# A change to a kernel

A Trainium2 kernel in raw Bass. Each change is traced through the code before it is run; then its result is given, and at the end why.

## The inputs

From the reference program:

~~~python
kernel_name = 'mk_xattn_seq_d4_seqx_r8_95a095'
~~~

The reference program's inputs, by name, type and shape:

~~~text
x: float32 [8, 128, 256]
ctx_2048: float32 [8, 128, 256]
mask_BxS2_bf1: bool [8, 128]
mask_BxS2_ik0: int32 [8, 128]
mask_1x1xSxS2_fc1: float32 [1, 1, 128, 128]
mask_Bx1xSxS2_ff1: float32 [8, 1, 128, 128]
L0_xattn_ln1_w: float32 [256]
L0_xattn_ln1_b: float32 [256]
L0_xattn_q_w: float32 [256, 256]
L0_xattn_q_b: float32 [256]
L0_xattn_k_w: float32 [256, 256]
L0_xattn_k_b: float32 [256]
L0_xattn_v_w: float32 [256, 256]
L0_xattn_v_b: float32 [256]
L0_xattn_cproj_w: float32 [256, 256]
L0_xattn_cproj_b: float32 [256]
L0_xattn_ln2_w: float32 [256]
L0_xattn_ln2_b: float32 [256]
L0_xattn_fc_w: float32 [256, 1024]
L0_xattn_fc_b: float32 [1024]
L0_xattn_proj_w: float32 [1024, 256]
L0_xattn_proj_b: float32 [256]
L1_xattn_q_w: float32 [256, 256]
L1_xattn_q_b: float32 [256]
L1_xattn_kv_w: float32 [256, 512]
L1_xattn_kv_b: float32 [512]
L1_xattn_out_w: float32 [256, 256]
L1_xattn_out_b: float32 [256]
L1_xattn_postnorm_w: float32 [256]
L1_xattn_mlp_w1: float32 [256, 1024]
L1_xattn_mlp_b1: float32 [1024]
L1_xattn_mlp_w2: float32 [1024, 256]
L1_xattn_mlp_b2: float32 [256]
L2_xattn_ln1_scale: float32 [256]
L2_xattn_ln1_offset: float32 [256]
L2_xattn_wq1: float32 [256, 2048]
L2_xattn_bq1: float32 [2048]
L2_xattn_wk1: float32 [256, 2048]
L2_xattn_bk1: float32 [2048]
L2_xattn_wv1: float32 [256, 2048]
L2_xattn_bv1: float32 [2048]
L2_xattn_wo1: float32 [2048, 256]
L2_xattn_bo1: float32 [256]
L2_xattn_bias_k1: float32 [1, 1, 16, 128]
L2_xattn_bias_v1: float32 [1, 1, 16, 128]
L2_xattn_ln2_scale: float32 [256]
L2_xattn_ln2_offset: float32 [256]
L2_xattn_wq2: float32 [256, 2048]
L2_xattn_bq2: float32 [2048]
L2_xattn_wk2: float32 [256, 2048]
L2_xattn_bk2: float32 [2048]
L2_xattn_wv2: float32 [256, 2048]
L2_xattn_bv2: float32 [2048]
L2_xattn_wo2: float32 [2048, 256]
L2_xattn_bo2: float32 [256]
L2_xattn_bias_k2: float32 [1, 1, 16, 128]
L2_xattn_bias_v2: float32 [1, 1, 16, 128]
L2_xattn_ln_mlp_scale: float32 [256]
L2_xattn_ln_mlp_offset: float32 [256]
L2_xattn_w_fc1: float32 [256, 1024]
L2_xattn_b_fc1: float32 [1024]
L2_xattn_w_fc2: float32 [1024, 256]
L2_xattn_b_fc2: float32 [256]
L3_xattn_ln1_s: float32 [256]
L3_xattn_ln1_b: float32 [256]
L3_xattn_w_qkv: float32 [256, 768]
L3_xattn_b_qkv: float32 [768]
L3_xattn_w_ao: float32 [256, 256]
L3_xattn_b_ao: float32 [256]
L3_xattn_ln2_s: float32 [256]
L3_xattn_ln2_b: float32 [256]
L3_xattn_w_q: float32 [256, 256]
L3_xattn_b_q: float32 [256]
L3_xattn_w_kv: float32 [256, 512]
L3_xattn_b_kv: float32 [512]
L3_xattn_w_co: float32 [256, 256]
L3_xattn_b_co: float32 [256]
L3_xattn_ln3_s: float32 [256]
L3_xattn_ln3_b: float32 [256]
L3_xattn_w1: float32 [256, 1024]
L3_xattn_b1: float32 [1024]
L3_xattn_w2: float32 [1024, 256]
L3_xattn_b2: float32 [256]
~~~

## The kernel

This version passes the check below. Parts that the changes do not touch are left out, as marked.

~~~python
import numpy as np
import concourse.bass as bass
from concourse import mybir
from concourse.alu_op_type import AluOpType as ALU
from contextlib import ExitStack, contextmanager
F32 = mybir.dt.float32
F32R = mybir.dt.float32r
ACT = mybir.ActivationFunctionType
AX = mybir.AxisListType
P = 128
B, S, D = 8, 128, 256
H, HD = 16, 16
HK = 128
F = 1024
G = 4
NG = B // G
NS = 2
SB = G // NS
T = SB * S
C = D // P
FC = F // P
HC = P // HD
BANK = 512
BIG = 3.4028234663852886e38
COLS = [("L0_ln1_w", 2), ("L0_ln1_b", 2), ("L0_q_b", 2), ("L0_k_b", 2), ("L0_v_b", 2), ("L0_ln2_w", 2),
# ... lines 26 to 32 left out
NCOL = sum(n for _, n in COLS)
ROWS = ["L0_cproj_b", "L0_proj_b", "L1_out_b", "L1_mlp_b2", "L2_bo1", "L2_bo2", "L2_b_fc2", "L3_b_ao", "L3_b_co",
        "L3_b2"]
WEIGHTS_A = [("L0_q_w", D, D), ("L0_k_w", D, D), ("L0_v_w", D, D), ("L0_cproj_w", D, D), ("L0_fc_w", D, F), ("L0_proj_w", F, D),
             ("L1_q_w", D, D), ("L1_k_w", D, D), ("L1_v_w", D, D), ("L1_out_w", D, D), ("L1_mlp_w1", D, F), ("L1_mlp_w2", F, D)]
WEIGHTS_C = [("L2_w_fc1", D, F), ("L2_w_fc2", F, D), ("L3_w_qkv", D, 3 * D), ("L3_w_ao", D, D), ("L3_w_q", D, D),
             ("L3_w_kv", D, 2 * D), ("L3_w_co", D, D), ("L3_w1", D, F), ("L3_w2", F, D)]
WEIGHT_COLS = sum(k // P * n for _, k, n in WEIGHTS_A)
assert WEIGHT_COLS == sum(k // P * n for _, k, n in WEIGHTS_C)
class Counter:
    def __init__(self, sem, base):
        self.sem, self.base, self.here = sem, base, 0
class Program:
    def __init__(self, nc, ctx, plan):
        self.nc, self.ctx, self.plan, self.found = nc, ctx, plan, {"seed": {}, "events": set()}
        self.engines = {"PE": nc.tensor, "ACT": nc.scalar, "DVE": nc.vector, "POOL": nc.gpsimd, "SP": nc.sync}
        self.counters, self.idle = {}, {}
        self.said = {}
        self.reached = {}
        self.turn, self.step = None, {}
        for name in ["PE", "ACT", "DVE", "POOL"] + list(plan.get("seed", {})):
            self.counter(name)
    def counter(self, name):
        if name not in self.counters:
            sem = self.ctx.enter_context(self.nc.semaphore(f"s_{name}"))
            seed = self.plan.get("seed", {}).get(name, 0)
            if seed:
                self.nc.sync.sem_inc(sem, seed)
            self.counters[name] = Counter(sem, seed)
        return self.counters[name]
    def say(self, name, instr, *events):
        c = self.counter(name)
        by = 1 if name in self.engines else 16
        instr.then_inc(c.sem, by)
        c.here += by
        for event in events:
            self.said[event] = (name, c.here, 0)
            self.found["events"].add(event)
        return instr
    def wait(self, engine, *events):
        most = {}
        for event in events:
            if event not in self.said:
                assert self.turn is None or event not in self.plan.get("events", ()), event
                continue
            name, value, back = self.said[event]
            value -= back * self.step.get(name, 0)
            most[name] = max(most.get(name, value), value)
        for name, value in most.items():
            if self.reached.get((engine, name), value - 1) >= value:
                continue
            self.reached[engine, name] = value
            c = self.counters[name]
            at = c.base + value
            if self.turn is not None and self.step.get(name, 0):
                at = self.turn * self.step[name] + at
            self.engines[engine].wait_ge(c.sem, at)
            if engine == "SP":
                self.wait_ahead(engine)
    def wait_ahead(self, engine):
        if self.turn is None:
            return
        if engine not in self.idle:
            self.idle[engine] = self.ctx.enter_context(self.nc.semaphore(f"idle_{engine}"))
        self.engines[engine].sem_inc(self.idle[engine], 1)
    def everyone(self, but=()):
        for name, c in self.counters.items():
            if name in but or not c.here:
                continue
            for engine in self.engines:
                if self.reached.get((engine, name), c.here - 1) < c.here:
                    self.engines[engine].wait_ge(c.sem, c.base + c.here)
        keep = {n for n in self.counters if n in but}
        self.said = {e: (n, v + 0, b) for e, (n, v, b) in self.said.items() if n in keep}
# ... lines 107 to 111 left out
    def loop(self, name, turns, but=()):
        self.everyone(but)
        plan = self.plan.get(name, {"step": {}, "said": {}})
        self.step = plan["step"]
        for event, (n, v) in plan["said"].items():
            self.said[event] = (n, v, 1)
        with self.nc.Fori(0, turns) as turn:
            self.turn = turn
            yield turn
        step = {n: c.here for n, c in self.counters.items() if c.here and n not in but}
        assert not self.plan or plan["step"] == step, (name, plan["step"], step)
        self.found[name] = {"step": step, "said": {e: (n, v) for e, (n, v, b) in self.said.items() if not b and n not in but}}
        for n, v in step.items():
            self.found["seed"][n] = max(self.found["seed"].get(n, 0), v)
            self.counters[n].base += (turns - 1) * v
        self.turn, self.step, self.reached = None, {}, {}
        self.said = {e: (n, v, 0) for e, (n, v, b) in self.said.items() if not b}
def staged(n, stages, at=None):
    for t in range(n + max(lag for lag, _ in stages)):
        if at and t in at:
            at[t]()
        for lag, stage in stages:
            if 0 <= t - lag < n:
                stage(t - lag)
def build(nc, ins, out, plan):
    with ExitStack() as ctx:
        p = Program(nc, ctx, plan)
        say, wait = p.say, p.wait
        pe, act, dve, pool, sp = nc.tensor, nc.scalar, nc.vector, nc.gpsimd, nc.sync
        def sb(name, shape, where=ctx, dtype=F32):
            return where.enter_context(nc.sbuf_tensor(name, shape, dtype))
        psum = ctx.enter_context(nc.psum_tensor("psum", [P, 8, BANK], F32))
        def bank(k):
            return psum[:, k, :]
        ident = sb("ident", [P, P])
        of_head = sb("of_head", [P, HC])
        cols = sb("cols", [P, NCOL])
        col_rows = sb("col_rows", [P, 2, P])
        rows = sb("rows", [P, len(ROWS), D])
        half = sb("half", [P, SB])
        weights = sb("weights", [P, WEIGHT_COLS])
        x_all = sb("x_all", [P, B, D])
        ctxT_all = sb("ctxT_all", [P, C, B * S])
        hT_all = sb("hT_all", [P, C, B * S])
        col, at = {}, 0
        for name, n in COLS:
            col[name] = cols[:, at:at + n]
            at += n
        def row(name):
            return rows[:, ROWS.index(name), :]
        for k in range(2):
            n = min(P, NCOL - k * P)
            say("dma_setup", sp.dma_start(col_rows[0:n, k, :], ins["cols"][k * P:k * P + n, :]), "cols loaded")
        w = {}
        def place_weights(table):
            at = 0
            for name, k, n in table:
                w[name] = weights[:, at:at + k // P * n].rearrange("p (c n) -> p c n", n=n)
                at += k // P * n
        pool.memset(half[:, :], -0.5)
        say("POOL", pool.memset(ident[:, :], 0.0), "ident cleared")
        say("POOL", pool.memset(of_head[:, :], 1.0), "of_head filled")
        wait("POOL", "ident cleared")
        say("POOL", pool.affine_select(out=ident[:, :], in_=ident[:, :], compare_op=ALU.not_equal, fill=1.0,
                                       base=0, pattern=[[-1, P]], channel_multiplier=1), "ident made")
        wait("POOL", "of_head filled")
        say("POOL", pool.affine_select(out=of_head[:, :], in_=of_head[:, :], compare_op=ALU.is_ge, fill=0.0, base=0,
                                       pattern=[[-HD, HC]], channel_multiplier=1), "of_head cut below")
        wait("POOL", "of_head cut below")
        say("POOL", pool.affine_select(out=of_head[:, :], in_=of_head[:, :], compare_op=ALU.is_ge, fill=0.0, base=HD - 1,
                                       pattern=[[HD, HC]], channel_multiplier=-1), "of_head made")
        wait("PE", "ident made")
        wait("PE", "cols loaded")
        for k in range(2):
            n = min(P, NCOL - k * P)
            say("PE", pe.transpose(bank(1)[:, k * P:k * P + n], col_rows[0:n, k, :], ident[0:n, 0:n]), "cols turned")
        wait("DVE", "cols turned")
        say("DVE", dve.tensor_copy(cols[:, :], bank(1)[:, 0:NCOL]), "cols made")
        wait("DVE", "cols made")
        scale16 = float(1.0 / np.sqrt(np.float32(HD)))
        scaleK = float(1.0 / np.sqrt(np.float32(HK)))
        scale_of = {"L0_q_b": scale16, "L1_q_b": 1.0 / HD, "L3_b_q": scale16, "L2_bq1": scaleK, "L2_bq2": scaleK}
        for name, scale in scale_of.items():
            dve.tensor_scalar(col[name], col[name], scale, None, ALU.mult)
        dve.tensor_scalar(col["L3_b_qkv"][:, 0:C], col["L3_b_qkv"][:, 0:C], scale16, None, ALU.mult)
        for j in "12":
            say("DVE", dve.tensor_tensor(col["L2_bk" + j], col["L2_bk" + j], col["L2_bias_k" + j], ALU.subtract), "cols made")
        lin = {"bank": 0, "engine": 0}
        def next_bank(of):
            lin["bank"] += 1
            return of[lin["bank"] % len(of)]
        def next_engine():
            lin["engine"] += 1
            return ("ACT", "DVE")[lin["engine"] % 2]
        ALL = tuple(range(8))
        UPPER = (4, 5, 6, 7)
        def affine(e, dst, src, scale, bias, *events):
            if e == "ACT":
                i = act.activation(dst, src, ACT.Identity, bias=0.0 if bias is None else bias,
                                   scale=1.0 if scale is None else scale)
            elif bias is None:
                i = dve.tensor_scalar(dst, src, 1.0 if scale is None else scale, None, ALU.mult)
            elif scale is None:
                i = dve.tensor_scalar(dst, src, bias, None, ALU.add)
            else:
                i = dve.tensor_scalar(dst, src, scale, bias, ALU.mult, ALU.add)
            say(e, i, *events)
        def norm(tag, x, batches, xn, st, rms=False):
            eps = 1e-6 if rms else 1e-5
            lo, hi = batches[0], batches[-1] + 1
            mean = st["mv"][:, lo:hi, 0]
            var = st["mv"][:, lo:hi, 1]
            wait("DVE", tag + "x ready")
            for b in batches:
                say("DVE", dve.bn_stats(st["bn"][:, 6 * b:6 * b + 6], x[:, b, :]), tag + "stats")
            wait("DVE", tag + "stats", tag + "ve read")
            p.wait_ahead("DVE")
            for b in batches:
                say("DVE", dve.bn_aggr(st["mv"][:, b, :], st["bn"][:, 6 * b:6 * b + 6]), tag + "moments")
            wait("DVE", tag + "moments")
            if rms:
                say("DVE", dve.tensor_tensor(st["ve"][:, lo:hi], mean, mean, ALU.mult), tag + "mean squared")
                wait("DVE", tag + "mean squared")
                say("DVE", dve.scalar_tensor_tensor(out=st["ve"][:, lo:hi], in0=st["ve"][:, lo:hi], scalar=eps, in1=var,
                                                    op0=ALU.add, op1=ALU.add), tag + "ve")
            else:
                say("DVE", dve.tensor_scalar(st["ve"][:, lo:hi], var, eps, None, ALU.add), tag + "ve")
            wait("POOL", tag + "ve")
            say("POOL", pool.tensor_tensor(st["rstd"][:, lo:hi], st["ve"][:, lo:hi], half[:, 0:hi - lo], ALU.pow),
                tag + "rstd", tag + "ve read")
            wait("DVE", tag + "rstd", tag + "xn turned")
            for b in batches:
                if rms:
                    i = dve.tensor_scalar(xn[:, b, :], x[:, b, :], st["rstd"][:, b:b + 1], None, ALU.mult)
                else:
                    i = dve.tensor_scalar(xn[:, b, :], x[:, b, :], st["mv"][:, b, 0:1], st["rstd"][:, b:b + 1],
                                          ALU.subtract, ALU.mult)
                say("DVE", i, tag + "xn ready", tag + "x normed")
        def to_features(src, ready, turned, dst, dst_ready, dst_free, scale=None, bias=None, banks=ALL, also=None,
                        engine=None):
            k = next_bank(banks)
            wait("PE", ready, f"bank {k} drained")
            for c in range(C):
                for b in range(SB):
                    i = pe.transpose(bank(k)[:, (c * SB + b) * P:(c * SB + b + 1) * P], src[:, b, c * P:(c + 1) * P], ident[:, :])
            say("PE", i, f"bank {k} filled", turned)
            e = engine or next_engine()
            wait(e, f"bank {k} filled", *dst_free)
            for c in range(C):
                affine(e, dst[:, c, :], bank(k)[:, c * T:(c + 1) * T], None if scale is None else scale[:, c:c + 1],
                       None if bias is None else bias[:, c:c + 1], dst_ready, f"bank {k} drained")
            if also is not None:
                affine(e, also, bank(k).rearrange("p (c t) -> p c t", c=C), None, None, f"bank {k} drained")
        def linear_features(wt, src, ready, used, n_out, drain, banks=ALL):
            for m in range(0, n_out, 2):
                k = next_bank(banks)
                wait("PE", ready, f"bank {k} drained")
                for n in range(2):
                    for c in range(C):
                        i = pe.matmul(bank(k)[:, n * T:(n + 1) * T], wt[:, c, (m + n) * P:(m + n + 1) * P], src[:, c, :],
                                      start=c == 0, stop=c == C - 1)
                say("PE", i, f"bank {k} filled", used)
                drain(m, k)
        def linear_tokens(wt, src, ready, used, banks=ALL):
            k = next_bank(banks)
            wait("PE", ready, f"bank {k} drained")
            for b in range(SB):
                for c in range(C):
                    i = pe.matmul(bank(k)[:, b * D:(b + 1) * D], src[:, c, b * P:(b + 1) * P], wt[:, c, :],
                                  start=c == 0, stop=c == C - 1)
            say("PE", i, f"bank {k} filled", used)
            return k
        class Stream:
            def __init__(self, t, where, n_src):
                def b(name, shape):
                    return sb(t + name, shape, where)
                self.t, self.n_src = t, n_src
                self.x, self.xb, self.xn = (b(n, [P, SB, D]) for n in ("x", "xb", "xn"))
                self.hT, self.cT, self.qT = (b(n, [P, C, T]) for n in ("hT", "cT", "qT"))
                self.kT = b("kT", [P, C, n_src, T])
                self.qm = b("qm", [P, C, HC, T])
                self.vaug = b("vaug", [P, n_src, SB, H, HD + 1])
                self.OT = b("OT", [P, SB, C, P])
                self.aT = self.qm[:, 0, :, :]
                self.on = b("on", [P, D])
                self.rec = b("rec", [P, H])
                self.st = {"bn": b("bn", [P, 6 * SB]), "mv": b("mv", [P, SB, 2]), "ve": b("ve", [P, SB]), "rstd": b("rstd", [P, SB])}
                say("POOL", pool.memset(self.vaug[:, :, :, :, HD:HD + 1], 1.0), "ones set")
            def norm(self, x=None, batches=range(SB), rms=False):
                norm(self.t, self.x if x is None else x, list(batches), self.xn, self.st, rms)
            def normed_features(self, scale, bias, banks=ALL):
                t = self.t
                to_features(self.xn, t + "xn ready", t + "xn turned", self.hT, t + "hT ready", [t + "hT used"], scale, bias, banks)
            def residual(self, name):
                t = self.t
                wait("POOL", t + "x ready", t + "xb used", t + "x normed")
                say("POOL", pool.tensor_tensor(self.xb[:, :, :], self.x[:, :, :],
                                               row(name).unsqueeze(1).to_broadcast([P, SB, D]), ALU.add), t + "xb ready", t + "x copied")
            def queries(self, wt, bias, scale, banks=ALL):
                t = self.t
                def drain(m, k):
                    wait("DVE", f"bank {k} filled", t + "qT used")
                    for n in range(2):
                        affine("DVE", self.qT[:, n, :], bank(k)[:, n * T:(n + 1) * T], scale, bias[:, n:n + 1],
                               t + "qT ready", f"bank {k} drained")
                    for n, e in enumerate(("ACT", "DVE")):
                        wait(e, t + "qT ready", t + "qm used", t + "aT used")
                        for j in range(HC):
                            affine(e, self.qm[:, n, j, :], self.qT[:, n, :], of_head[:, j:j + 1], None, t + f"qm {n} ready", t + "qT used")
                linear_features(wt, self.hT, t + "hT ready", t + "hT used", C, drain, banks)
            def keys(self, wt, bias, src, ready, used, s, banks=ALL):
                t = self.t
                def drain(m, k):
                    e = next_engine()
                    wait(e, f"bank {k} filled", t + "kT used")
                    for n in range(2):
                        affine(e, self.kT[:, n, s, :], bank(k)[:, n * T:(n + 1) * T], None, bias[:, n:n + 1], t + f"kT {s} ready",
                               f"bank {k} drained")
                linear_features(wt, src, ready, used, C, drain, banks)
            def values(self, wt, src, ready, used, s, banks=ALL):
                t = self.t
                k = linear_tokens(wt, src, ready, used, banks)
                wait("ACT", f"bank {k} filled", t + "vaug used")
                affine("ACT", self.vaug[:, s, :, :, 0:HD].rearrange("p b h d -> p (b h) d"),
                       bank(k).rearrange("p (g d) -> p g d", d=HD), None, None, t + "vaug ready", f"bank {k} drained")
            def mlp_up(self, w1, b1, func):
                t = self.t
                def drain(m, k):
                    wait("ACT", f"bank {k} filled", t + "aT used", t + "qm used")
                    for n in range(2):
                        say("ACT", act.activation(self.aT[:, m + n, :], bank(k)[:, n * T:(n + 1) * T], func,
                                                  bias=b1[:, m + n:m + n + 1]), t + "aT ready", f"bank {k} drained")
                linear_features(w1, self.hT, t + "hT ready", t + "hT used", FC, drain)
            def mlp_down(self, w2):
                t = self.t
                k = next_bank(ALL)
                wait("PE", t + "aT ready", f"bank {k} drained")
                for b in range(SB):
                    for c in range(FC):
                        i = pe.matmul(bank(k)[:, b * D:(b + 1) * D], self.aT[:, c, b * P:(b + 1) * P], w2[:, c, :],
                                      start=c == 0, stop=c == FC - 1)
                say("PE", i, f"bank {k} filled", t + "aT used")
                wait("DVE", f"bank {k} filled", t + "xb ready", t + "x copied", t + "x turned", t + "x stored")
                say("DVE", dve.tensor_tensor(self.x[:, :, :], bank(k).rearrange("p (b d) -> p b d", b=SB), self.xb[:, :, :],
                                             ALU.add), t + "x ready", t + "xb used", f"bank {k} drained")
        def attention(streams, sh, n_src, mask_stage, v_bias, w_out, into_xb, after, at):
            per = 8 // n_src
            nk = n_src * S
            n_batch = H // per
            units = [(s, b, k * per // HC, k * per % HC, k % 2) for s in streams for b in range(SB) for k in range(n_batch)]
            def drained(r):
                return f"bank {2 * r} drained", f"bank {2 * r + 1} drained"
            def scores(u):
                s, b, c, h0, r = units[u]
                wait("PE", s.t + f"qm {c} ready", *(s.t + f"kT {n} ready" for n in range(n_src)), *drained(r))
                both = psum[:, 2 * r:2 * r + 2, :].rearrange("p g k -> p (g k)")
                for n in range(per):
                    i = pe.matmul(both[:, n * nk:(n + 1) * nk], s.qm[:, c, h0 + n, b * S:(b + 1) * S],
                                  s.kT[:, c, 0:n_src, b * S:(b + 1) * S], start=True, stop=True)
                say("PE", i, f"banks {r} scored", s.t + "qm used", s.t + "kT used")
            def softmax(u):
# ... lines 373 to 376 left out
                sc = psum[:, 2 * r:2 * r + 2, :].rearrange("p g (h k) -> p (g h) k", k=nk)
                wait("DVE", f"banks {r} scored", f"tile {v} turned")
                mask_stage(s, b, sc, tv, per, nk, v, drained(r))
                mx = sh["max"][:, u % 2, 0:per]
                wait("DVE", f"tile {v} masked", f"max {u % 2} used")
                say("DVE", dve.tensor_reduce(mx, tv, AX.X, ALU.max), f"max {u % 2}")
                wait("POOL", f"max {u % 2}")
                say("POOL", pool.tensor_tensor(tv, tv, mx.unsqueeze(2).to_broadcast([P, per, nk]), ALU.subtract),
                    f"tile {v} shifted", f"max {u % 2} used")
                wait("ACT", f"tile {v} shifted")
                say("ACT", act.activation(tile[:, :], tile[:, :], ACT.Exp), f"tile {v} exp")
            def turn(u):
                v = u % len(sh["tiles"])
                for n in range(2):
                    wait("PE", f"tile {v} exp", f"bank {4 + n} drained")
                    for q in range(4):
                        i = pe.transpose(bank(4 + n)[:, q * P:(q + 1) * P], sh["tiles"][v][:, (4 * n + q) * P:(4 * n + q + 1) * P], ident[:, :])
                    say("PE", i, f"bank {4 + n} filled", f"tile {v} turned")
                    wait("ACT", f"bank {4 + n} filled", f"PT {u % 2} used")
                    say("ACT", act.copy(sh["PT"][:, u % 2, n, :], bank(4 + n)), f"PT {u % 2} {n} ready", f"bank {4 + n} drained")
# ... lines 397 to 408 left out
            def last(stage):
                return lambda u: stage(*units[u][0:2]) if u % n_batch == n_batch - 1 else None
            def divide(s, b):
                t = s.t
                ov = bank(6)[:, 0:H * 17].rearrange("p (h d) -> p h d", d=17)
                wait("DVE", "bank 6 filled", t + "on turned")
                say("DVE", dve.reciprocal(s.rec[:, :].unsqueeze(2), ov[:, :, 16:17]), t + "rec")
                wait("DVE", t + "rec")
                say("DVE", dve.tensor_tensor(s.on[:, :].rearrange("p (h d) -> p h d", d=HD), ov[:, :, 0:HD],
                                             s.rec[:, :].unsqueeze(2).to_broadcast([P, H, HD]), ALU.mult), t + "on ready", "bank 6 drained")
            def features(s, b):
                t = s.t
                wait("PE", t + "on ready", "bank 7 drained")
                for c in range(C):
                    i = pe.transpose(bank(7)[:, c * P:(c + 1) * P], s.on[:, c * P:(c + 1) * P], ident[:, :])
                say("PE", i, "bank 7 filled", t + "on turned")
                wait("DVE", "bank 7 filled", t + f"OT {b} used")
                for c in range(C):
                    affine("DVE", s.OT[:, b, c, :], bank(7)[:, c * P:(c + 1) * P], None, v_bias[:, c:c + 1], t + f"OT {b} ready", "bank 7 drained")
            def project(s, b):
                t = s.t
                wait("PE", t + f"OT {b} ready", "bank 7 drained")
                for c in range(C):
                    i = pe.matmul(bank(7)[:, 0:D], s.OT[:, b, c, :], w_out[:, c, :], start=c == 0, stop=c == C - 1)
                say("PE", i, "bank 7 filled", t + f"OT {b} used")
                wait("DVE", "bank 7 filled", t + "xb ready", *([] if into_xb else [t + "x copied", t + "x turned"]))
                say("DVE", dve.tensor_tensor((s.xb if into_xb else s.x)[:, b, :], bank(7)[:, 0:D], s.xb[:, b, :], ALU.add),
                    t + "x ready", t + "xb used", "bank 7 drained")
                after(s, b)
            staged(len(units), [(2, turn), (0, scores), (0, softmax), (3, weigh), (3, last(divide)), (4, last(features)),
                                (5, last(project))], at)
        def shared_buffers(where, t):
            return {"tiles": [sb(f"{t}tile{k}", [P, 2 * BANK], where) for k in range(3)],
                    "PT": sb(t + "PT", [P, 2, 2, BANK], where), "max": sb(t + "max", [P, 2, 8], where)}
        def block(streams, sh, project_in, n_src, mask_stage, v_bias, w_out, row_out, into_xb, rms, scale_bias, mlp):
            for s in streams:
                s.residual(row_out)
            project_in(streams[0], ALL)
            attention(streams, sh, n_src, mask_stage, v_bias, w_out, into_xb,
                      lambda s, b: s.norm(s.xb if into_xb else s.x, [b], rms), {2: lambda: project_in(streams[1], UPPER)})
            if mlp is not None:
                run_mlp(streams, scale_bias, *mlp)
        def run_mlp(streams, scale_bias, w1, b1, func, w2, row_out):
            first, second = streams
            for s in streams:
                s.residual(row_out)
            first.normed_features(*scale_bias)
            first.mlp_up(w1, b1, func)
            second.normed_features(*scale_bias)
            first.mlp_down(w2)
            second.mlp_up(w1, b1, func)
            second.mlp_down(w2)
        raw = {f"{n}{k}": sb(f"raw {n}{k}", [P, C, HK]) for n in "qk" for k in range(2)}
        raw["v"], raw["o"] = sb("raw v", [P, C, 2 * HK]), sb("raw o", [P, 2, D])
        def load_qk_weights(j, k, head):
            for n in "qk":
                wait("SP", f"w{n}{k} cut")
                say(f"dma_w{n}{k}", sp.dma_start(raw[f"{n}{k}"][:, :, :], ins[f"w{n}{j}"].rearrange("(c p) n -> p c n", p=P)[:, :, bass.ds(head * HK, HK)]),
                    f"w{n}{k} loaded")
        def load_first(j):
            load_qk_weights(j, 1, 0)
        with ExitStack() as scope:
            streams = [Stream(f"A{k} ", scope, 2) for k in range(NS)]
            sh = shared_buffers(scope, "A ")
            m0 = sb("m0", [P, B, S], scope)
            m1 = sb("m1", [P, B, 2, S], scope)
            m0_raw = sh["tiles"][0][:, 0:B * S // 4].bitcast(mybir.dt.uint8)
            m1_raw = sh["tiles"][1][:, :].bitcast(mybir.dt.int32)
            say("dma_setup2", sp.dma_start(m0_raw, ins["mask_bf1"].partition_broadcast(P)), "key masks loaded")
            say("dma_setup2", sp.dma_start(m1_raw, ins["mask_ik0"].partition_broadcast(P)), "key masks loaded")
            say("dma_setup2", sp.dma_start(rows[:, :, :].rearrange("p a b -> p (a b)"), ins["rows"].partition_broadcast(P)),
                "key masks loaded")
            place_weights(WEIGHTS_A)
            late, done = ("L0 attention weights", "L0 MLP weights", "L1 weights"), 0
            for counter, n in zip(late, (4, 6, len(WEIGHTS_A))):
                until = sum(k // P * cols_ for _, k, cols_ in WEIGHTS_A[:n])
                say(counter, act.dma_start(weights[:, done:until], ins["weights_a"][:, done:until]), counter)
                done = until
            say("POOL", pool.memset(m1[:, :, 1, :], 0.0), "m1 cleared")
            wait("DVE", "key masks loaded")
            dve.tensor_scalar(m0[:, :, :].rearrange("p b s -> p (b s)"), m0_raw, 0.0, -BIG, ALU.is_equal, ALU.mult)
            say("DVE", dve.tensor_scalar(m1[:, :, 0, :], m1_raw.rearrange("p (b s) -> p b s", b=B), 0.0, -BIG, ALU.is_equal,
                                         ALU.mult), "masks made")
            load_first(1)
            with p.loop("A", NG, but=late) as turn:
                for k, s in enumerate(streams):
                    wait("SP", s.t + "x ready", s.t + "x stored", s.t + "x copied", s.t + "x normed", s.t + "x turned", s.t + "xn turned")
                    for name, dst in (("x", s.x), ("ctx", s.xn)):
                        say(f"dma_{name}{k}", sp.dma_start(dst[:, :, :], ins[name].rearrange("b s d -> s b d")[:, bass.ds(turn * G + k * SB, SB), :]),
                            s.t + {"x": "x ready", "ctx": "ctx loaded"}[name])
                for k, s in enumerate(streams):
                    to_features(s.xn, s.t + "ctx loaded", s.t + "xn turned", s.cT, s.t + "cT ready", [s.t + "cT used"], engine="DVE",
                                also=ctxT_all[:, :, bass.ds(turn * G * S + k * T, T)])
                    s.norm()
                def key_mask(mask, n):
                    def stage(s, b, sc, tv, per, nk, v, drained):
                        i = turn * G + streams.index(s) * SB + b
                        mb = mask[:, bass.ds(i, 1), :].to_broadcast([P, per, nk])
                        say("DVE", dve.tensor_tensor(tv, sc, mb, ALU.add), f"tile {v} masked", *drained)
                    return stage
                def project_in0(s, banks):
                    t = s.t
                    wait("PE", "L0 attention weights")
                    s.normed_features(col["L0_ln1_w"], col["L0_ln1_b"], banks)
                    s.queries(w["L0_q_w"], col["L0_q_b"], scale16, banks)
                    s.keys(w["L0_k_w"], col["L0_k_b"], s.cT, t + "cT ready", t + "cT used", 0, banks)
                    s.values(w["L0_v_w"], s.cT, t + "cT ready", t + "cT used", 0, banks)
                block(streams, sh, project_in0, 1, key_mask(m0, 1), col["L0_v_b"], w["L0_cproj_w"], "L0_cproj_b", False, False,
                      None, None)
                wait("PE", "L0 MLP weights")
                run_mlp(streams, (col["L0_ln2_w"], col["L0_ln2_b"]), w["L0_fc_w"], col["L0_fc_b"], ACT.Gelu_apprx_tanh,
                        w["L0_proj_w"], "L0_proj_b")
                def project_in1(s, banks):
                    t = s.t
                    wait("PE", "L1 weights")
                    to_features(s.x, t + "x ready", t + "x turned", s.hT, t + "hT ready", [t + "hT used"], banks=banks)
                    s.queries(w["L1_q_w"], col["L1_q_b"], 1.0 / HD, banks)
                    for n, (src, name) in enumerate(((s.cT, "cT"), (s.hT, "hT"))):
                        s.keys(w["L1_k_w"], col["L1_k_b"], src, f"{t}{name} ready", f"{t}{name} used", n, banks)
                        s.values(w["L1_v_w"], src, f"{t}{name} ready", f"{t}{name} used", n, banks)
                block(streams, sh, project_in1, 2, key_mask(m1[:, :, :, :].rearrange("p b n s -> p b (n s)"), 2), col["L1_v_b"],
                      w["L1_out_w"], "L1_out_b", True, True, (col["L1_postnorm_w"], None),
                      (w["L1_mlp_w1"], col["L1_mlp_b1"], ACT.Gelu_apprx_tanh, w["L1_mlp_w2"], "L1_mlp_b2"))
                for k, s in enumerate(streams):
                    t = s.t
                    s.norm()
                    to_features(s.xn, t + "xn ready", t + "xn turned", hT_all[:, :, bass.ds(turn * G * S + k * T, T)], t + "hT_all", [],
                                col["L2_ln1_scale"], col["L2_ln1_offset"], engine="DVE")
                    wait("POOL", t + "x ready")
                    p.wait_ahead("POOL")
                    say("POOL", pool.tensor_tensor(x_all[:, bass.ds(turn * G + k * SB, SB), :], s.x[:, :, :],
                                                   row("L2_bo1").unsqueeze(1).to_broadcast([P, SB, D]), ALU.add), t + "x stored")
        p.everyone()
        place_weights(WEIGHTS_C)
        with ExitStack() as scope:
            NP_ = H // 2
            PIECE = WEIGHT_COLS // (NP_ - 2)
            def b2(name, shape):
                return sb(f"B {name}", shape, scope)
            def parts(name, shape):
                return [sb(f"B {name} {part}", shape, scope, F32R) for part in ("hi", "lo")]
            PASSES = ((0, 0), (0, 1), (1, 0))
# ... lines 551 to 556 left out
            PT = b2("PT", [P, 2, 2, BANK])
            OT = [parts(f"OT{k}", [P, B * S]) for k in range(2)]
# ... lines 559 to 564 left out
            xs, xn = ([t[:, n * SB * D:(n + 1) * SB * D].rearrange("p (b d) -> p b d", b=SB) for t in tiles] for n in range(2))
            def cut_all(src, dst, name):
                for c in range(C):
                    say("ACT", act.copy(dst[0][:, c, :], src[:, c, :]), f"{name} hi")
                    wait("DVE", f"{name} hi")
                    say("DVE", dve.tensor_tensor(dst[1][:, c, :], src[:, c, :], dst[0][:, c, :], ALU.subtract), f"{name} cut")
            def cut_weights(n):
                wait("POOL", f"w{n} loaded", f"{n} projected")
                p.wait_ahead("POOL")
                say("POOL", pool.tensor_copy(cut[n][0][:, :, :], raw[n][:, :, :]), f"w{n} hi")
                wait("POOL", f"w{n} hi")
                say("POOL", pool.tensor_tensor(cut[n][1][:, :, :], raw[n][:, :, :], cut[n][0][:, :, :], ALU.subtract), f"w{n} cut")
            def cross_attention(j):
                def load_qk_biases(k, head):
                    wait("POOL", f"q {k} ready", f"k {k} ready")
                    p.wait_ahead("POOL")
                    pool.tensor_copy(bcol[:, k, 0:1], col[f"L2_bq{j}"][:, bass.ds(head, 1)])
                    say("POOL", pool.tensor_copy(bcol[:, k, 1:2], col[f"L2_bk{j}"][:, bass.ds(head, 1)]), f"bias {k} ready")
                def load_v(turn):
                    wait("SP", "wv cut")
                    say("dma_wv", sp.dma_start(raw["v"][:, :, :], ins[f"wv{j}"].rearrange("(c p) n -> p c n", p=P)[:, :, bass.ds(turn * 2 * HK, 2 * HK)]),
                        "wv loaded")
                def load_o(turn):
                    wait("SP", "wo cut")
                    say("dma_wo", sp.dma_start(raw["o"][:, :, :], ins[f"wo{j}"].rearrange("(h p) n -> p h n", p=P)[:, bass.ds(turn * 2, 2), :]),
                        "wo loaded")
                def load_bias_v(turn):
                    wait("POOL", "OT 0 ready", "OT 1 ready")
                    p.wait_ahead("POOL")
                    say("POOL", pool.tensor_copy(bvcol[:, :], col[f"L2_bias_v{j}"][:, bass.ds(turn * 2, 2)]), "bias_v ready")
                def project(kind, k, slot, banks):
# ... lines 596 to 603 left out
                    e = {"q": "DVE", "k": "ACT"}[kind]
                    wait(e, f"bank {banks[0]} filled", f"bias {k} ready", f"head {slot} scored")
                    affine(e, dst[slot][:, :], psum[:, banks[0]:banks[0] + 2, :].rearrange("p a b -> p (a b)"),
                           scaleK if kind == "q" else None, bcol[:, k, 0:1] if kind == "q" else bcol[:, k, 1:2],
# ... lines 608 to 617 left out
                    say("DVE", dve.tensor_tensor(vv[:, 2 * n:2 * n + 2, :], bank(b_).rearrange("p (k d) -> p k d", k=2),
                                                 bv[:, bass.ds(turn * 2 * HK, 2 * HK)].unsqueeze(1).to_broadcast([P, 2, 2 * HK]), ALU.add),
                        f"bank {b_} drained", "v ready")
                def scores(h):
                    wait("PE", f"q {1 - h} ready", f"k {1 - h} ready", f"bank {2 * h} drained", f"bank {2 * h + 1} drained")
                    for b in range(B):
                        i = pe.matmul(bank(2 * h + b // 4)[:, (b % 4) * S:(b % 4 + 1) * S], qT[h][:, b * S:(b + 1) * S],
                                      kT[h][:, b * S:(b + 1) * S], start=True, stop=True)
                    say("PE", i, f"bank {2 * h} filled", f"head {h} scored")
                def exponentials(h):
# ... lines 628 to 631 left out
                    say("DVE", dve.tensor_reduce(mx, sc, AX.X, ALU.max), f"keys' max {h}")
                    wait("DVE", f"keys' max {h}")
                    say("DVE", dve.tensor_scalar(mx, mx, 0.0, None, ALU.max), f"max {h} ready")
                    wait("DVE", f"max {h} ready", f"tile {h} turned")
                    say("DVE", dve.tensor_tensor(tv, sc, mx.unsqueeze(2).to_broadcast([P, B, S]), ALU.subtract), f"tile {h} shifted",
                        f"bank {2 * h} drained", f"bank {2 * h + 1} drained")
# ... lines 638 to 640 left out
                def divide_by_sum(h):
                    own, total, rec = (st2[n][:, h, :] for n in ("own", "sum", "rec"))
                    tv = tiles[h][:, :].rearrange("p (b k) -> p b k", k=S)
                    wait("DVE", f"tile {h} exp")
                    say("DVE", dve.tensor_reduce(total, tv, AX.X, ALU.add), f"keys' sum {h}")
                    wait("DVE", f"keys' sum {h}")
                    say("DVE", dve.tensor_tensor(total, total, own, ALU.add), f"sum {h} ready")
                    wait("DVE", f"sum {h} ready", f"tile {h} divided")
                    say("DVE", dve.reciprocal(rec, total), f"rec {h} ready")
                    wait("POOL", f"rec {h} ready")
                    say("POOL", pool.tensor_tensor(tv, tv, rec.unsqueeze(2).to_broadcast([P, B, S]), ALU.mult), f"tile {h} divided")
                def turn_weights(h):
                    for n in range(2):
                        wait("PE", f"tile {h} divided", f"bank {4 + n} drained")
                        for k in range(4):
                            i = pe.transpose(bank(4 + n)[:, k * P:(k + 1) * P], tiles[h][:, (4 * n + k) * P:(4 * n + k + 1) * P], ident[:, :])
                        say("PE", i, f"bank {4 + n} filled", f"tile {h} turned")
                        wait("ACT", f"bank {4 + n} filled", f"v {h} weighed")
                        say("ACT", act.copy(PT[:, h, n, :], bank(4 + n)), f"PT {h} {n} ready", f"bank {4 + n} drained")
# ... lines 660 to 669 left out
                        say("DVE", dve.scalar_tensor_tensor(out=OT[h][1][:, n * BANK:(n + 1) * BANK], in0=bank(6 + n),
                                                            scalar=bvcol[:, h:h + 1], in1=OT[h][0][:, n * BANK:(n + 1) * BANK],
                                                            op0=ALU.add, op1=ALU.subtract), f"OT {h} ready", f"bank {6 + n} drained")
# ... lines 673 to 681 left out
                    say("DVE", dve.tensor_tensor(x_all[:, 2 * n:2 * n + 2, :], x_all[:, 2 * n:2 * n + 2, :],
                                                 bank(b_).rearrange("p (k d) -> p k d", k=2), ALU.add), f"x {n} added", f"bank {b_} drained")
                def pair(turn, first, last):
# ... lines 685 to 693 left out
                    if first:
                        wait("POOL", "bv loaded")
                        say("POOL", pool.tensor_tensor(bv[:, :], bv[:, :], PT[:, :, :, :].rearrange("p a b c -> p (a b c)"),
                                                       ALU.subtract), "bv made")
                        wait("DVE", "bv made")
                    cut_weights("v")
                    scores(0)
# ... lines 701 to 725 left out
                    weigh(1)
                say("dma_bv", sp.dma_start(bv[:, :], ins[f"bv{j}"].partition_broadcast(P)), "bv loaded")
                say("dma_bv", sp.dma_start(PT[:, :, :, :].rearrange("p a b c -> p (a b c)"), ins[f"bias_v{j}"].partition_broadcast(P)), "bv loaded")
                load_qk_biases(1, 0)
                cut_weights("q1")
                cut_weights("k1")
                cut_all(hT_all, hT, "q source")
                wait("PE", "q source cut")
                project("q", 1, 0, (0, 1))
                if j == 1:
                    cut_all(ctxT_all, cT, "k source")
                    wait("PE", "k source cut")
                project("k", 1, 0, (2, 3))
                pair(0, True, False)
                with p.loop(f"B{j}", NP_ - 2) as turn:
                    if j == 1:
                        say("weights C", sp.dma_start(weights[:, bass.ds(turn * PIECE, PIECE)], ins["weights_c"][:, bass.ds(turn * PIECE, PIECE)]))
                    pair(turn + 1, False, False)
                pair(NP_ - 1, False, True)
# ... lines 745 to 748 left out
            p.everyone()
            for n in range(B // SB):
                x_, t = xs[n % 2], f"N{n % 2} "
                wait("POOL", t + "x normed")
                say("POOL", pool.tensor_copy(x_[:, :, :], x_all[:, n * SB:(n + 1) * SB, :]), t + "x ready")
                pool.tensor_tensor(x_all[:, n * SB:(n + 1) * SB, :], x_all[:, n * SB:(n + 1) * SB, :],
                                   row("L2_bo2").unsqueeze(1).to_broadcast([P, SB, D]), ALU.add)
                norm(t, x_, list(range(SB)), xn[n % 2], norm_st[n % 2])
                to_features(xn[n % 2], t + "xn ready", t + "xn turned", hT_all[:, :, n * T:(n + 1) * T], t + "hT_all", [],
                            col["L2_ln2_scale"], col["L2_ln2_offset"])
            p.everyone()
            cross_attention(2)
        p.everyone()
        with ExitStack() as scope:
            streams = [Stream(f"C{k} ", scope, 1) for k in range(NS)]
            sh = shared_buffers(scope, "C ")
            ms = sb("ms", [P, 2, 1, S], scope)
            mc = sb("mc", [P, 2, B, S], scope)
            mg = sb("mg", [P, 2, G, S], scope)
            say("dma_masks", sp.dma_start(ms[:, 0, 0, :], ins["mask_fc1"]), "masks loaded")
            say("dma_masks", sp.dma_start(mc[:, 0, :, :], ins["mask_ff1"].rearrange("b q k -> q b k")), "masks loaded")
            wait("DVE", "masks loaded")
            for m in (ms, mc):
                say("DVE", dve.tensor_scalar(m[:, 1, :, :], m[:, 0, :, :], 10000.0, -10000.0, ALU.mult, ALU.add), "masks made")
            with p.loop("C", NG) as turn:
                for k, s in enumerate(streams):
                    t = s.t
                    wait("POOL", t + "x stored", t + "cT used")
                    p.wait_ahead("POOL")
                    say("POOL", pool.tensor_copy(s.x[:, :, :], x_all[:, bass.ds(turn * G + k * SB, SB), :]), t + "x ready")
                    say("POOL", pool.tensor_copy(s.cT[:, :, :], ctxT_all[:, :, bass.ds(turn * G * S + k * T, T)]), t + "cT ready")
                    s.norm()
                wait("POOL", "group mask used")
                p.wait_ahead("POOL")
                say("POOL", pool.tensor_copy(mg[:, :, :, :], mc[:, :, bass.ds(turn * G, G), :]), "group mask")
                run_mlp(streams, (col["L2_ln_mlp_scale"], col["L2_ln_mlp_offset"]), w["L2_w_fc1"], col["L2_b_fc1"], ACT.Gelu,
                        w["L2_w_fc2"], "L2_b_fc2")
                def float_mask(mask, which):
                    def stage(s, b, sc, tv, per, nk, v, drained):
                        i = which(streams.index(s) * SB + b)
                        wait("DVE", "group mask")
                        say("DVE", dve.tensor_tensor(tv, sc, mask[:, 0, i:i + 1, :].to_broadcast([P, per, S]), ALU.mult),
                            f"tile {v} multiplied", *drained)
                        wait("DVE", f"tile {v} multiplied")
                        say("DVE", dve.tensor_tensor(tv, tv, mask[:, 1, i:i + 1, :].to_broadcast([P, per, S]), ALU.add),
                            f"tile {v} masked", "group mask used")
                    return stage
                def project_self(s, banks):
                    wt, bq, t = w["L3_w_qkv"], col["L3_b_qkv"], s.t
                    s.normed_features(col["L3_ln1_s"], col["L3_ln1_b"], banks)
                    s.queries(wt[:, :, 0:D], bq[:, 0:2], scale16, banks)
                    s.keys(wt[:, :, D:2 * D], bq[:, 2:4], s.hT, t + "hT ready", t + "hT used", 0, banks)
                    s.values(wt[:, :, 2 * D:3 * D], s.hT, t + "hT ready", t + "hT used", 0, banks)
                def project_cross(s, banks):
                    wt, bk, t = w["L3_w_kv"], col["L3_b_kv"], s.t
                    s.normed_features(col["L3_ln2_s"], col["L3_ln2_b"], banks)
                    s.queries(w["L3_w_q"], col["L3_b_q"], scale16, banks)
                    s.keys(wt[:, :, 0:D], bk[:, 0:2], s.cT, t + "cT ready", t + "cT used", 0, banks)
                    s.values(wt[:, :, D:2 * D], s.cT, t + "cT ready", t + "cT used", 0, banks)
                for s in streams:
                    s.norm()
                block(streams, sh, project_self, 1, float_mask(ms, lambda i: 0), col["L3_b_qkv"][:, 4:6], w["L3_w_ao"],
                      "L3_b_ao", False, False, None, None)
                block(streams, sh, project_cross, 1, float_mask(mg, lambda i: i), col["L3_b_kv"][:, 2:4], w["L3_w_co"],
                      "L3_b_co", False, False, (col["L3_ln3_s"], col["L3_ln3_b"]),
                      (w["L3_w1"], col["L3_b1"], ACT.Gelu_apprx_tanh, w["L3_w2"], "L3_b2"))
                for k, s in enumerate(streams):
                    wait("SP", s.t + "x ready")
                    say(f"dma_out{k}", sp.dma_start(out.rearrange("b s d -> s b d")[:, bass.ds(turn * G + k * SB, SB), :], s.x[:, :, :]), s.t + "x stored")
        p.everyone()
        return p.found
INPUTS = {
    "x": (B, S, D), "ctx": (B, S, D), "mask_bf1": (B * S,), "mask_ik0": (B * S,), "mask_fc1": (S, S),
    "mask_ff1": (B, S, S), "cols": (NCOL, P), "rows": (len(ROWS) * D,),
    "bv1": (H * HK,), "bv2": (H * HK,), "bias_v1": (H * HK,), "bias_v2": (H * HK,),
    "wq1": (D, H * HK), "wk1": (D, H * HK), "wv1": (D, H * HK), "wo1": (H * HK, D),
    "wq2": (D, H * HK), "wk2": (D, H * HK), "wv2": (D, H * HK), "wo2": (H * HK, D),
    "weights_a": (P, WEIGHT_COLS), "weights_c": (P, WEIGHT_COLS),
}
INPUT_TYPES = {"mask_bf1": mybir.dt.uint8, "mask_ik0": mybir.dt.int32}
def declare_and_build(nc, plan):
    ins = {n: nc.dram_tensor(f"in_{n}", s, INPUT_TYPES.get(n, F32), kind="ExternalInput").ap() for n, s in INPUTS.items()}
    out = nc.dram_tensor("out_0", (B, S, D), F32, kind="ExternalOutput").ap()
    return build(nc, ins, out, plan)
# ... lines 833 to 858 left out
~~~

## The check

Each version is built for the chip and then run in the instruction-level simulator with its race detector on. The run must end, and the outputs must be finite and agree with the reference within bounds. A version can fail by a data race, a semaphore race, a deadlock, NaN or inf, wrong values, a read of memory that it has not written, or a refusal by the build. The simulator fills memory that was never written with NaN and refuses most reads of bytes that still belong to an earlier tile.

## Change 1, to the kernel above

~~~diff
--- before.py
+++ after.py
@@ -186,7 +186,7 @@
             n = min(P, NCOL - k * P)
             say("PE", pe.transpose(bank(1)[:, k * P:k * P + n], col_rows[0:n, k, :], ident[0:n, 0:n]), "cols turned")
         wait("DVE", "cols turned")
-        say("DVE", dve.tensor_copy(cols[:, :], bank(1)[:, 0:NCOL]), "cols made")
+        say("DVE", dve.tensor_copy(cols[:, :], bank(1)[:, 0:NCOL]), "cols made", "bank 1 drained")
         wait("DVE", "cols made")
         scale16 = float(1.0 / np.sqrt(np.float32(HD)))
         scaleK = float(1.0 / np.sqrt(np.float32(HK)))
@@ -247,8 +247,7 @@
                     i = dve.tensor_scalar(xn[:, b, :], x[:, b, :], st["mv"][:, b, 0:1], st["rstd"][:, b:b + 1],
                                           ALU.subtract, ALU.mult)
                 say("DVE", i, tag + "xn ready", tag + "x normed")
-        def to_features(src, ready, turned, dst, dst_ready, dst_free, scale=None, bias=None, banks=ALL, also=None,
-                        engine=None):
+        def to_features(src, ready, turned, dst, dst_ready, dst_free, scale=None, bias=None, banks=ALL, engine=None):
             k = next_bank(banks)
             wait("PE", ready, f"bank {k} drained")
             for c in range(C):
@@ -260,8 +259,6 @@
             for c in range(C):
                 affine(e, dst[:, c, :], bank(k)[:, c * T:(c + 1) * T], None if scale is None else scale[:, c:c + 1],
                        None if bias is None else bias[:, c:c + 1], dst_ready, f"bank {k} drained")
-            if also is not None:
-                affine(e, also, bank(k).rearrange("p (c t) -> p c t", c=C), None, None, f"bank {k} drained")
         def linear_features(wt, src, ready, used, n_out, drain, banks=ALL):
             for m in range(0, n_out, 2):
                 k = next_bank(banks)
@@ -297,6 +294,12 @@
                 self.rec = b("rec", [P, H])
                 self.st = {"bn": b("bn", [P, 6 * SB]), "mv": b("mv", [P, SB, 2]), "ve": b("ve", [P, SB]), "rstd": b("rstd", [P, SB])}
                 say("POOL", pool.memset(self.vaug[:, :, :, :, HD:HD + 1], 1.0), "ones set")
+            def fetch(self, turn, k):
+                t = self.t
+                wait("POOL", t + "x stored", t + "x copied", t + "x normed", t + "x turned", t + "cT used")
+                p.wait_ahead("POOL")
+                say("POOL", pool.tensor_copy(self.x[:, :, :], x_all[:, bass.ds(turn * G + k * SB, SB), :]), t + "x ready")
+                say("POOL", pool.tensor_copy(self.cT[:, :, :], ctxT_all[:, :, bass.ds(turn * G * S + k * T, T)]), t + "cT ready")
             def norm(self, x=None, batches=range(SB), rms=False):
                 norm(self.t, self.x if x is None else x, list(batches), self.xn, self.st, rms)
             def normed_features(self, scale, bias, banks=ALL):
@@ -474,16 +477,22 @@
             m1 = sb("m1", [P, B, 2, S], scope)
             m0_raw = sh["tiles"][0][:, 0:B * S // 4].bitcast(mybir.dt.uint8)
             m1_raw = sh["tiles"][1][:, :].bitcast(mybir.dt.int32)
-            say("dma_setup2", sp.dma_start(m0_raw, ins["mask_bf1"].partition_broadcast(P)), "key masks loaded")
-            say("dma_setup2", sp.dma_start(m1_raw, ins["mask_ik0"].partition_broadcast(P)), "key masks loaded")
-            say("dma_setup2", sp.dma_start(rows[:, :, :].rearrange("p a b -> p (a b)"), ins["rows"].partition_broadcast(P)),
-                "key masks loaded")
             place_weights(WEIGHTS_A)
+            ctx_raw = hT_all[:, :, :].rearrange("p c t -> p (c t)").rearrange("p (b d) -> p b d", b=B)
+            say("dma_ctx", sp.dma_start(ctx_raw, ins["ctx"].rearrange("b s d -> s b d")), "ctx loaded")
+            say("dma_x", sp.dma_start(x_all[:, :, :], ins["x"].rearrange("b s d -> s b d")), "x loaded")
             late, done = ("L0 attention weights", "L0 MLP weights", "L1 weights"), 0
             for counter, n in zip(late, (4, 6, len(WEIGHTS_A))):
                 until = sum(k // P * cols_ for _, k, cols_ in WEIGHTS_A[:n])
-                say(counter, act.dma_start(weights[:, done:until], ins["weights_a"][:, done:until]), counter)
+                say(counter, sp.dma_start(weights[:, done:until], ins["weights_a"][:, done:until]), counter)
                 done = until
+                if n == 4:
+                    say("dma_setup2", sp.dma_start(m0_raw, ins["mask_bf1"].partition_broadcast(P)), "key masks loaded")
+                    say("dma_setup2", sp.dma_start(m1_raw, ins["mask_ik0"].partition_broadcast(P)), "key masks loaded")
+                    say("dma_setup2", sp.dma_start(rows[:, :, :].rearrange("p a b -> p (a b)"), ins["rows"].partition_broadcast(P)),
+                        "key masks loaded")
+            for n in range(B // SB):
+                to_features(ctx_raw[:, n * SB:(n + 1) * SB, :], "ctx loaded", "ctx turned", ctxT_all[:, :, n * T:(n + 1) * T], "ctxT ready", [])
             say("POOL", pool.memset(m1[:, :, 1, :], 0.0), "m1 cleared")
             wait("DVE", "key masks loaded")
             dve.tensor_scalar(m0[:, :, :].rearrange("p b s -> p (b s)"), m0_raw, 0.0, -BIG, ALU.is_equal, ALU.mult)
@@ -492,13 +501,7 @@
             load_first(1)
             with p.loop("A", NG, but=late) as turn:
                 for k, s in enumerate(streams):
-                    wait("SP", s.t + "x ready", s.t + "x stored", s.t + "x copied", s.t + "x normed", s.t + "x turned", s.t + "xn turned")
-                    for name, dst in (("x", s.x), ("ctx", s.xn)):
-                        say(f"dma_{name}{k}", sp.dma_start(dst[:, :, :], ins[name].rearrange("b s d -> s b d")[:, bass.ds(turn * G + k * SB, SB), :]),
-                            s.t + {"x": "x ready", "ctx": "ctx loaded"}[name])
-                for k, s in enumerate(streams):
-                    to_features(s.xn, s.t + "ctx loaded", s.t + "xn turned", s.cT, s.t + "cT ready", [s.t + "cT used"], engine="DVE",
-                                also=ctxT_all[:, :, bass.ds(turn * G * S + k * T, T)])
+                    s.fetch(turn, k)
                     s.norm()
                 def key_mask(mask, n):
                     def stage(s, b, sc, tv, per, nk, v, drained):
@@ -772,11 +775,7 @@
                 say("DVE", dve.tensor_scalar(m[:, 1, :, :], m[:, 0, :, :], 10000.0, -10000.0, ALU.mult, ALU.add), "masks made")
             with p.loop("C", NG) as turn:
                 for k, s in enumerate(streams):
-                    t = s.t
-                    wait("POOL", t + "x stored", t + "cT used")
-                    p.wait_ahead("POOL")
-                    say("POOL", pool.tensor_copy(s.x[:, :, :], x_all[:, bass.ds(turn * G + k * SB, SB), :]), t + "x ready")
-                    say("POOL", pool.tensor_copy(s.cT[:, :, :], ctxT_all[:, :, bass.ds(turn * G * S + k * T, T)]), t + "cT ready")
+                    s.fetch(turn, k)
                     s.norm()
                 wait("POOL", "group mask used")
                 p.wait_ahead("POOL")
~~~

### Trace

1. The hunks in order.
 - Setup: the copy that builds `cols` from bank 1 also says "bank 1 drained".
 - `to_features`: parameter `also` and its extra drain are removed.
 - `Stream.fetch`: new; POOL copies from `x_all` and `ctxT_all` into `x` and `cT`.
 - Scope A: `ctx` is loaded whole into `hT_all`, viewed as `ctx_raw`, on counter `dma_ctx`; `x` goes into `x_all` on `dma_x`. Weight DMAs move from ACT to SP, and the mask and row DMAs go behind the first weight DMA. Four `to_features` calls fill `ctxT_all`.
 - Loop A: per-turn DMAs and ctx transposes are replaced by `s.fetch(turn, k)`.
 - Loop C: the inline copies are replaced by `fetch`, which has more waits.

2. Bank 1. Is the first new transpose free to write it? `lin["bank"]` starts at 0, so the four calls take banks 1, 2, 3, 4. Bank 1 was written by "cols turned" and read by `dve.tensor_copy(cols[:, :], bank(1)[:, 0:NCOL])`. That copy now says "bank 1 drained", and `wait("PE", ready, f"bank {k} drained")` waits for it. No printed line touches banks 2, 3 and 4 earlier, so the skipped wait for them is harmless.

3. `also`. The only call that passed it is in the old loop A, and that call is removed. The remaining printed calls use `banks`, `engine`, `scale` and `bias`, positionally in unchanged order or by keyword. No argument is stranded.

4. View and DMA shapes. `hT_all` is [128, 2, 1024], so 2048 columns; `(b d)` with b=8 gives d=256. The source `b s d -> s b d` is [128, 8, 256], and `x_all` is [128, 8, 256]. Dim 0 is the partitions on both sides, with later dims inside the row. No SBUF is added.

5. The transposes. Call n reads `ctx_raw[:, 2n:2n+2, :]` after PE waits for "ctx loaded", the full 16 of `dma_ctx`. PE already waited for "ident made". For c, b the output columns are `(c*2+b)*128` up to 512, one bank. The drain writes `dst[:, c, :]` from `bank(k)[:, c*256:(c+1)*256]` into `ctxT_all[:, :, n*256:(n+1)*256]`.
 - Engines by `next_engine`: DVE, ACT, DVE, ACT. Both may read PSUM, on different banks, and each waits for its own bank to fill.
 - Layout: batch 2n+b sits at column (2n+b)*128. `fetch` reads from `turn*512 + k*256`: turn 0, k=0 is batches 0–1; turn 1, k=1 starts at 768, batches 6–7. This agrees.

6. Who waits for "x loaded"? No explicit wait names it. `p.loop` begins with `self.everyone(but)`, and `but` is only `late`. The printed loop in `everyone` issues `wait_ge(c.sem, c.base + c.here)` on all engines for every other used counter, `dma_x` at 16 included. POOL therefore passes it before the first `fetch`. The same barrier covers the ACT and DVE drains into `ctxT_all`, and PE's reads of `ctx_raw` before loop A overwrites `hT_all`. Lines at the end of `everyone` are left out, but the waiting part is printed.

7. Weights on SP. `say(counter, sp.dma_start(...), counter)` keeps names and increments of 16. PE still waits for "L0 attention weights", "L0 MLP weights" and "L1 weights" before the matmuls; those counters are in `but`, so their events survive the barrier and have step 0 in the loop. One counter per weight DMA means no partial completions mix. `dma_setup2` carries three DMAs, and DVE waits for 48, the full total, so every one has landed. The Trainium skill says an intermediate count proves nothing; this wait uses none. Queue order is not relied on.

8. Loop A, `fetch` writing `x`. The removed SP waits were "x ready", "x stored", "x copied", "x normed", "x turned", "xn turned". `fetch` lacks "x ready" and "xn turned".
 - Does the lost "x ready" leave the DVE write of `x` in `mlp_down` unordered? In the previous turn POOL does `wait("POOL", t + "x ready")` and then says "x stored"; `fetch` waits for "x stored". The chain runs DVE write, POOL copy, fetch.
 - "xn turned" guarded the ctx DMA into `xn`. `fetch` does not write `xn`; `norm` keeps `wait("DVE", tag + "rstd", tag + "xn turned")`.
 - Readers of `x`: DVE `norm` ("x normed"), POOL `residual` ("x copied"), PE in `project_in1` ("x turned"), POOL store ("x stored"). All are waited for. POOL-to-POOL orders go through the POOL semaphore.

9. `cT`. Its readers are the keys and values matmuls of L0 and L1, all on PE, saying "cT used"; the last is the L1 n=0 values call. `fetch` waits for that event from the previous turn. PE waits for "cT ready", now said by POOL after the `cT` copy. The old DVE drains of `cT` no longer exist.

10. `x_all` in place. Turn 0 fetches slots 0–3 and stores to 0–3 at its end; turn 1 uses 4–7. The store into slot 0 waits for an `x` derived from the fetched `x`, so the read precedes the write. Section B then finds L1's result plus bias in all eight slots.

11. Turn arithmetic. An event carried back has `at = turn*step + base + v - step`. At turn 0 this is at most base, which the loop's opening barrier already guarantees. `v - step` is not below minus the seed, so no negative threshold arises.

12. Can the POOL order deadlock? It runs fetch 0, the `pow` for stream 0, fetch 1, the `pow` for stream 1. The `pow` waits for DVE "ve", which needs only fetch 0. Every other fetch wait refers to the previous turn. SP has no work in loop A and meets the others at the next `everyone`.

13. Bank shift. Loop A formerly started at bank counter 0 and spent two on ctx; now it starts at 4, a shift of two for later allocations. The engine counter is 4, so parity is kept. Could the shift break attention? The second projection runs at t=2 on banks 4–7, before `turn` at t=2 and before `weigh` begins at t=3. Every printed allocation waits for its bank's "drained" event, whichever number it gets. `weigh` is left out, but its first call still comes later.

14. Loop C. "x stored" follows SP's wait for "x ready" and the output DMA, and "cT used" remains. "x copied" and "x normed" are extra. "C0 x turned" is never said, so it is neither in `said` nor in the plan's events, and the assertion in `wait` holds. Operands are the same POOL SBUF copies as before.

15. Norm and residual after `fetch`. DVE waits for "x ready" from POOL before `bn_stats`. `residual` waits for "x ready", "xb used" and "x normed"; `rows` came with `dma_setup2`, covered by the barrier.

16. Weighing. No fault was found. The riskiest new access is POOL's first read of `x_all` with no named wait on "x loaded"; `self.everyone(but)` at the head of the loop closes it. Next is the reuse of `hT_all` as raw ctx, closed by the same barrier. The remaining risk lies in the left-out end of `everyone`. The forecast is a pass.

Verdict before the run: it passes the check (chance of passing: 89 in 100).

### Result

The version passed the check.

## Why change 1 passed

A near version failed with a data race:

~~~text
PsumBankConflict: PSUM bank conflict (core 0): PE WRITE(psum) and the earlier DVE READ(psum) both use PSUM bank 1, partitions 0-31, and nothing orders them: the earlier instruction is DVE instruction #1 and engine PE is only synchronized with DVE instructions through #0.
Prior Instruction I-80 : DVE TensorCopy wait:S[s_PE]>=160 out=[dt.float32@cols_set:[[218, 128], [1, 218]]] in=[dt.float32@psum_set+512:[[4096, 128], [1, 218]]]  update:S[s_DVE]++1
[cut]
~~~

From that version to this one:

~~~diff
--- before.py
+++ after.py
@@ -187,5 +187,5 @@
             say("PE", pe.transpose(bank(1)[:, k * P:k * P + n], col_rows[0:n, k, :], ident[0:n, 0:n]), "cols turned")
         wait("DVE", "cols turned")
-        say("DVE", dve.tensor_copy(cols[:, :], bank(1)[:, 0:NCOL]), "cols made")
+        say("DVE", dve.tensor_copy(cols[:, :], bank(1)[:, 0:NCOL]), "cols made", "bank 1 drained")
         wait("DVE", "cols made")
         scale16 = float(1.0 / np.sqrt(np.float32(HD)))
~~~

The change moves the ctx transposes out of loop A, and that is where it could most easily have broken. `lin["bank"]` starts at 0 and `next_bank` adds one first, so the first new `to_features` call takes bank 1. The setup copy `dve.tensor_copy(cols[:, :], bank(1)[:, 0:NCOL])` reads that same bank.

Before the change, the first `next_bank` user stood inside loop A, behind the `self.everyone(but)` that opens `p.loop`. The new calls run ahead of that barrier, so only `wait("PE", ready, f"bank {k} drained")` can hold PE back. By the code, `wait` skips any event not in `self.said` when it is outside a loop. Without the added name, PE would wait for the ctx load and not for the copy.

The near version shows this. Its message names the PE write and the DVE TensorCopy read on bank 1, with PE synchronized with DVE "through #0" while the copy is #1. The only differing line adds "bank 1 drained" to that copy's `say`.

The rule that two engines must be ordered on one bank and partitions comes from the message. The Trainium skill's PSUM page says such an overlap raises `PSUM_COLLISION` on trn2; not run on a chip.

The trace in hindsight. The forecast was right. Step 2 decided it: bank 1 for the first call, and the new event on the copy that reads it. The near run confirms that this event is what orders PE behind the copy. Step 16 put its "riskiest new access" at `x_all`; the near run broke at bank 1 instead, which step 2 had already closed. 

The simulator result fits the closing of the `x_all` load by `everyone`, the `hT_all` reuse and the bank shift, but it does not show which line orders each. Steps 6 and 16 rested partly on the left-out end of `everyone`, and step 13 on the left-out `weigh`. None of this settles anything about a chip.

To carry over. When PSUM work is moved ahead of a barrier, check that the last reader of each bank it takes announces the event that the writer waits for, above all where the wait helper silently skips events nobody has said.
